# A change to a kernel

A Trainium2 kernel in Tile for eight cores. Each change is traced through the code before it is run; then its result is given, and at the end why.

## The inputs

From the reference program:

~~~python
kernel_name = 'mk_vit_tower_cls_d1_tok_img1024_r4_96278c'
~~~

The reference program's inputs, by name, type and shape, before any split over the cores:

~~~text
x: bfloat16 [64, 3, 96, 96]
cls_tok: bfloat16 [1, 1, 256]
L0_tok_W_lin: bfloat16 [256, 768]
L0_tok_b_lin: bfloat16 [256]
L0_tok_class_token: bfloat16 [1, 1, 256]
L0_tok_position_embeddings: bfloat16 [1, 37, 256]
L0_attn_w_qkv: bfloat16 [768, 256]
L0_attn_w_proj: bfloat16 [256, 256]
L0_attn_b_proj: bfloat16 [256]
L0_attn_w_dwc: bfloat16 [256, 3]
L0_attn_b_dwc: bfloat16 [256]
L0_ffn_gate_w: bfloat16 [8, 256]
L0_ffn_gate_b: bfloat16 [8]
L0_ffn_rms_w: bfloat16 [8]
L0_ffn_w1: bfloat16 [8, 256, 512]
L0_ffn_b1: bfloat16 [8, 512]
L0_ffn_w2: bfloat16 [8, 512, 256]
L0_ffn_b2: bfloat16 [8, 256]
~~~

## The kernel

This version passes the check below.

~~~python
import numpy as np
import ml_dtypes
from contextlib import ExitStack
from concourse import mybir
BF = mybir.dt.bfloat16
F32 = mybir.dt.float32
ALU = mybir.AluOpType
ACTF = mybir.ActivationFunctionType
AX = mybir.AxisListType
NG = 2
GI = 4
NT = 38
GT = GI * NT
TT = 76
D = 256
E = 8
H = 512
def input_shard_spec():
    return {"x": (("core_a", "core_b", "hbm"), None, None, None)}
def const_table():
    t = np.zeros((128, 344), np.float32)
    t[:, 0:128] = np.eye(128)
    t[:, 128:136] = np.kron(np.eye(8), np.ones((16, 1)))
    t[:, 136:264] = np.kron(np.eye(8), np.ones((16, 16)))
    t[0:NT, 264] = 1
    t[64:64 + NT, 265] = 1
    sel = np.zeros((40, 2, NT), np.float32)
    sel[0, :, 0] = 1
    sel[1, :, 1] = 1
    for j in range(1, NT):
        sel[j + 1, :, j] = 1
    sel[39, :, 2:] = 1
    t[0:40, 266:342] = sel.reshape(40, TT)
    return t.astype(ml_dtypes.bfloat16)
def kernel(tc, ins, outs):
    nc = tc.nc
    out = outs[0]
    with ExitStack() as ctx:
        cst = ctx.enter_context(tc.sbuf_pool(name="cst", bufs=1))
        gp = ctx.enter_context(tc.sbuf_pool(name="gp", bufs=2))
        wk = ctx.enter_context(tc.sbuf_pool(name="wk", bufs=4))
        php = ctx.enter_context(tc.psum_pool(name="php", bufs=2))
        pf = ctx.enter_context(tc.psum_pool(name="pf", bufs=3))
        pe = ctx.enter_context(tc.psum_pool(name="pe", bufs=2))
        py = ctx.enter_context(tc.psum_pool(name="py", bufs=1))
        x_rows = ins["x"].rearrange("i c (h p) w -> (i c h) (p w)", p=16)
        xs = [cst.tile([72, 1536], BF, name=f"xs{g}") for g in range(NG)]
        ct = cst.tile([128, 344], BF, name="ct")
        wlin = cst.tile([128, 2, 768], BF, name="wlin")
        wqkv = cst.tile([128, 6, D], BF, name="wqkv")
        wproj = cst.tile([128, 2, D], BF, name="wproj")
        crow = cst.tile([40, D], BF, name="crow")
        ctd = nc.inline_tensor(const_table(), name="const_table")
        nc.sync.dma_start(out=xs[0][:], in_=x_rows[0:72, :])
        nc.scalar.dma_start(out=ct[:], in_=ctd[:, :])
        nc.scalar.dma_start(out=wlin[:], in_=ins["L0_tok_W_lin"].rearrange("(a p) f -> p a f", p=128))
        nc.sync.dma_start(out=crow[0:1, :], in_=ins["cls_tok"].rearrange("a b d -> (a b) d"))
        nc.sync.dma_start(out=crow[1:2, :], in_=ins["L0_tok_class_token"].rearrange("a b d -> (a b) d"))
        nc.gpsimd.dma_start(out=crow[2:39, :], in_=ins["L0_tok_position_embeddings"].rearrange("a b d -> (a b) d"))
        nc.gpsimd.dma_start(out=crow[39:40, :], in_=ins["L0_tok_b_lin"].rearrange("(a d) -> a d", a=1))
        nc.sync.dma_start(out=wqkv[:], in_=ins["L0_attn_w_qkv"].rearrange("(a p) f -> p a f", p=128))
        nc.sync.dma_start(out=xs[1][:], in_=x_rows[72:144, :])
        nc.sync.dma_start(out=wproj[:], in_=ins["L0_attn_w_proj"].rearrange("(a p) f -> p a f", p=128))
        ident, hb8, bm, par, sel = ct[:, 0:128], ct[:, 128:136], ct[:, 136:264], ct[:, 264:266], ct[0:40, 266:342]
        nc.scalar.preload_act_table(ACTF.Gelu)
        mhalf = cst.tile([128, 2], F32, name="mhalf")
        ebase = cst.tile([128, 2, 8], F32, name="ebase")
        ones = cst.tile([128, 128], BF, name="ones")
        zero = cst.tile([128, 128], BF, name="zero")
        nc.vector.memset(zero[:], 0.0)
        nc.vector.memset(ones[:], 1.0)
        nc.vector.memset(mhalf[:], -0.5)
        eps6 = cst.tile([128, 1], F32, name="eps6")
        nc.vector.memset(eps6[:], 1e-6)
        nc.vector.memset(ebase[:], float(np.e))
        warm = cst.tile([128, 2], F32, name="warm")
        nc.gpsimd.tensor_tensor(warm[:], ebase[:, 0, 0:2], mhalf[:], ALU.pow)
        wdwc = cst.tile([128, 2, 3], BF, name="wdwc")
        bdwc = cst.tile([128, 2], BF, name="bdwc")
        bproj = cst.tile([1, D], BF, name="bproj")
        gatew = cst.tile([8, D], BF, name="gatew")
        gateb = cst.tile([1, 8], BF, name="gateb")
        rmsw = cst.tile([1, 8], BF, name="rmsw")
        b1r = cst.tile([8, H], BF, name="b1r")
        b2r = cst.tile([8, D], BF, name="b2r")
        with nc.allow_non_contiguous_dma("small parameter columns"):
            nc.gpsimd.dma_start(out=wdwc[:], in_=ins["L0_attn_w_dwc"].rearrange("(a p) t -> p a t", p=128))
            nc.gpsimd.dma_start(out=bdwc[:], in_=ins["L0_attn_b_dwc"].rearrange("(a p) -> p a", p=128))
        nc.gpsimd.dma_start(out=bproj[:], in_=ins["L0_attn_b_proj"].rearrange("(a d) -> a d", a=1))
        nc.gpsimd.dma_start(out=b1r[:], in_=ins["L0_ffn_b1"][:, :])
        nc.gpsimd.dma_start(out=b2r[:], in_=ins["L0_ffn_b2"][:, :])
        nc.gpsimd.dma_start(out=gatew[:], in_=ins["L0_ffn_gate_w"][:, :])
        nc.gpsimd.dma_start(out=gateb[:], in_=ins["L0_ffn_gate_b"].rearrange("(a d) -> a d", a=1))
        nc.gpsimd.dma_start(out=rmsw[:], in_=ins["L0_ffn_rms_w"].rearrange("(a d) -> a d", a=1))
        w1 = [cst.tile([128, 2, H], BF, name=f"w1_{e}") for e in range(E)]
        w2 = [cst.tile([128, 4, D], BF, name=f"w2_{e}") for e in range(E)]
        for e in range(E):
            nc.sync.dma_start(out=w1[e][:], in_=ins["L0_ffn_w1"][e].rearrange("(p a) h -> p a h", a=2))
            nc.sync.dma_start(out=w2[e][:], in_=ins["L0_ffn_w2"][e].rearrange("(p a) d -> p a d", a=4))
        xT = [cst.tile([128, 6, GI, NT], BF, name=f"xT{g}") for g in range(NG)]
        xhT = [cst.tile([128, 2, GI, 64], BF, name=f"xhT{g}") for g in range(NG)]
        k3 = [cst.tile([128, 2, GI, 64], BF, name=f"k3{g}") for g in range(NG)]
        aL = [cst.tile([128, 2, GI, NT], BF, name=f"aL{g}") for g in range(NG)]
        aR = [cst.tile([128, 2, GI, NT], BF, name=f"aR{g}") for g in range(NG)]
        for g in range(NG):
            nc.vector.memset(xT[g][:, :, :, 0:2], 0.0)
        for g in range(NG):
            nc.gpsimd.memset(xhT[g][:, :, :, NT:64], 0.0)
            nc.gpsimd.memset(k3[g][:, :, :, NT:64], 1.0)
            nc.gpsimd.memset(aL[g][:], 0.0)
            nc.gpsimd.memset(aR[g][:], 0.0)
        wlT = cst.tile([128, 6, D], BF, name="wlT")
        wqT = cst.tile([128, 2, 768], BF, name="wqT")
        wpT = cst.tile([128, 2, D], BF, name="wpT")
        wpj = cst.tile([128, 3, 2, D], BF, name="wpj")
        taps = cst.tile([128, 2, 3], F32, name="taps")
        pconst = cst.tile([1, D], BF, name="pconst")
        gT = cst.tile([128, 2, 8], BF, name="gT")
        b1T = cst.tile([128, 4, 8], F32, name="b1T")
        rws = cst.tile([128, 8], F32, name="rws")
        S = [dict() for _ in range(NG)]
        def ps(shape, dt, name, tag):
            return (pe if tag == "pe" else pf).tile(shape, dt, name=name, tag=tag)
        def prep_lin():
            for c3 in range(2):
                wp = pe.tile([128, 3, D], BF, name="wp", tag="pe")
                for k in range(3):
                    for a in range(2):
                        ck = c3 + 2 * k
                        nc.tensor.transpose(wp[:, k, a * 128:(a + 1) * 128], wlin[:, a, ck * 128:(ck + 1) * 128], ident)
                wl = wlT[:].rearrange("p (k c) d -> p c k d", c=2)
                nc.scalar.copy(wl[:, c3], wp[:])
        def prep_qkv():
            for o0 in (2, 4, 0):
                wp = pe.tile([128, 2, D], BF, name="wp", tag="pe")
                for cc in range(2):
                    for o in range(2):
                        nc.tensor.transpose(wp[:, cc, o * 128:(o + 1) * 128],
                                            wqkv[:, o0 + o, cc * 128:(cc + 1) * 128], ident)
                nc.scalar.copy(wqT[:, :, o0 * 128:(o0 + 2) * 128], wp[:])
        def prep_proj():
            nc.gpsimd.tensor_copy(taps[:], wdwc[:])
            nc.gpsimd.tensor_scalar_add(taps[:, :, 1:2], taps[:, :, 1:2], 1.0)
            wp = pe.tile([128, 2, D], BF, name="wp", tag="pe")
            for cc in range(2):
                for o in range(2):
                    nc.tensor.transpose(wp[:, cc, o * 128:(o + 1) * 128], wproj[:, o, cc * 128:(cc + 1) * 128], ident)
            nc.scalar.copy(wpT[:], wp[:])
            for j in range(3):
                for cc in range(2):
                    if j == 1:
                        nc.scalar.activation(wpj[:, j, cc, :], wp[:, cc, :], ACTF.Copy, scale=taps[:, cc, j:j + 1])
                    else:
                        nc.gpsimd.tensor_scalar_mul(wpj[:, j, cc, :], wpT[:, cc, :], taps[:, cc, j:j + 1])
            crp = pe.tile([1, D], F32, name="crp", tag="pe")
            for cc in range(2):
                nc.tensor.matmul(crp[:], bdwc[:, cc:cc + 1], wpT[:, cc, :], start=(cc == 0), stop=False)
            nc.tensor.matmul(crp[:], ones[0:1, 0:1], bproj[:], start=False, stop=True)
            nc.scalar.copy(pconst[:], crp[:])
        def prep_small():
            sp = pf.tile([128, 6, 8], BF, name="sp", tag="pf")
            gv = gatew[:].rearrange("e (p a) -> e a p", a=2)
            bv = b1r[:].rearrange("e (p a) -> e a p", a=4)
            for a in range(2):
                nc.tensor.transpose(sp[:, a, :], gv[:, a, :], ident[0:8, 0:8])
            for a in range(4):
                nc.tensor.transpose(sp[:, 2 + a, :], bv[:, a, :], ident[0:8, 0:8])
            nc.scalar.copy(b1T[:], sp[:, 2:6, :])
            nc.scalar.copy(gT[:], sp[:, 0:2, :])
            rwp = pf.tile([128, 8], F32, name="rwp", tag="pf")
            nc.tensor.matmul(rwp[:], ones[0:1, :], rmsw[:], start=True, stop=True)
            nc.scalar.copy(rws[:], rwp[:])
        def layernorm(g, dst):
            h = S[g]["h"]
            st = wk.tile([TT, 2, 6], F32, name="st")
            mv = wk.tile([TT, 2, 2], F32, name="mv")
            ve = wk.tile([TT, 2], F32, name="ve")
            rs = wk.tile([TT, 2], F32, name="rs")
            nm = wk.tile([TT, 2], F32, name="nm")
            for i in range(2):
                nc.vector.bn_stats(st[:, i], h[:, i, :])
            for i in range(2):
                nc.vector.bn_aggr(mv[:, i], st[:, i])
            nc.vector.tensor_scalar_add(ve[:], mv[:, :, 1], 1e-5)
            nc.gpsimd.tensor_tensor(rs[:], ve[:], mhalf[0:TT, :], ALU.pow)
            nc.vector.scalar_tensor_tensor(nm[:], mv[:, :, 0], -1.0, rs[:], ALU.mult, ALU.mult)
            nc.scalar.activation(dst[:, 0, :], h[:, 0, :], ACTF.Identity, bias=nm[:, 0:1], scale=rs[:, 0:1])
            if g == 0:
                nc.vector.tensor_scalar(dst[:, 1, :], h[:, 1, :], mv[:, 1, 0:1], rs[:, 1:2], ALU.subtract, ALU.mult)
            else:
                nc.scalar.activation(dst[:, 1, :], h[:, 1, :], ACTF.Identity, bias=nm[:, 1:2], scale=rs[:, 1:2])
        def front(g):
            A = g == 0
            t1 = "pe" if A else "pf"
            xq = gp.tile([72, 2, 6, 128], BF, name="xq")
            for half in range(2):
                src = xs[g][:].rearrange("r (p w x) -> r w p x", p=16, w=6)[:, :, half * 8:half * 8 + 8, :]
                (nc.vector if A else nc.gpsimd).tensor_copy(xq[:, half].rearrange("r w (p x) -> r w p x", p=8), src)
            h = php.tile([TT, 2, D], F32, name="h")
            nc.tensor.matmul(h[:], zero[0:1, 0:TT], zero[0:1, 0:1].to_broadcast([1, 2 * D]), start=True, stop=False,
                             skip_group_check=True)
            S[g]["h"] = h
            yield
            for half in range(2):
                xp = pf.tile([128, 6, 72], BF, name="xp", tag="pf")
                for wx in range(6):
                    nc.tensor.transpose(xp[:, wx, :], xq[:, half, wx, :], ident[0:72, 0:72])
                for c in range(3):
                    dst = xT[g][:, c * 2 + half, :, 2:NT].rearrange("p i (h w) -> p i h w", h=6)
                    srcp = xp[:].rearrange("p w (i c h) -> p c i h w", i=GI, c=3)[:, c]
                    if c == 1 or g == 1:
                        nc.scalar.copy(dst, srcp)
                    else:
                        nc.vector.tensor_copy(dst, srcp)
            yield
            xTf = xT[g][:].rearrange("p k i t -> p k (i t)")
            for half in range(2):
                for i in range(2):
                    for k in (half, half + 2, half + 4):
                        nc.tensor.matmul(h[:, i, :], xTf[:, k, i * TT:(i + 1) * TT], wlT[:, k, :], start=False,
                                         stop=False, skip_group_check=True)
            for i in range(2):
                nc.tensor.matmul(h[:, i, :], sel, crow[:], start=False, stop=True, skip_group_check=True)
            yield
            xh = gp.tile([TT, 2, D], BF, name="xh")
            layernorm(g, xh)
            yield
            lnT = ps([128, 2, GT], BF, "lnT", t1)
            for i in range(2):
                for cc in range(2):
                    nc.tensor.transpose(lnT[:, cc, i * TT:(i + 1) * TT], xh[:, i, cc * 128:(cc + 1) * 128],
                                        ident[0:TT, 0:TT])
            for i in range(2):
                (nc.vector.tensor_copy if i == 0 and A else nc.scalar.copy)(
                    xhT[g][:, :, 2 * i:2 * i + 2, 0:NT],
                    lnT[:, :, i * TT:(i + 1) * TT].rearrange("p c (i t) -> p c i t", t=NT))
            yield
            kp = ps([128, 2, GT], F32, "kp", t1)
            for hf in range(2):
                for cc in range(2):
                    nc.tensor.matmul(kp[:, hf, :], wqT[:, cc, 256 + hf * 128:256 + (hf + 1) * 128],
                                     xhT[g][:, cc, :, 0:NT], start=(cc == 0), stop=(cc == 1))
            k1 = gp.tile([128, 2, GT], BF, name="k1")
            k2 = gp.tile([128, 2, GT], BF, name="k2")
            nc.scalar.activation(k1[:], kp[:], ACTF.Relu)
            nc.scalar.activation(k2[:], k1[:], ACTF.Square, bias=eps6[:, 0:1])
            nc.vector.scalar_tensor_tensor(k3[g][:, :, :, 0:NT].rearrange("p c i t -> p (c i) t"),
                                           k1[:].rearrange("p c (i t) -> p (c i) t", t=NT), 1e-6,
                                           k2[:].rearrange("p c (i t) -> p (c i) t", t=NT), ALU.add, ALU.mult)
            vp = pf.tile([128, 2, D], F32, name="vp", tag="pf")
            for pr in range(2):
                for cc in range(2):
                    nc.tensor.matmul(vp[:, pr, :], xhT[g][:, cc, 2 * pr:2 * pr + 2, :].rearrange("p i t -> p (i t)"),
                                     wqT[:, cc, 512:768], start=(cc == 0), stop=(cc == 1))
            vS = gp.tile([128, 2, D], BF, name="vS")
            nc.scalar.copy(vS[:], vp[:])
            yield
            qp = pf.tile([128, 2, GT], F32, name="qp", tag="pf")
            for hf in range(2):
                for cc in range(2):
                    nc.tensor.matmul(qp[:, hf, :], wqT[:, cc, hf * 128:(hf + 1) * 128],
                                     xhT[g][:, cc, :, 0:NT], start=(cc == 0), stop=(cc == 1))
            q1 = gp.tile([128, 2, GT], BF, name="q1")
            q2 = gp.tile([128, 2, GT], BF, name="q2")
            q3 = gp.tile([128, 2, GT], BF, name="q3")
            nc.scalar.activation(q1[:], qp[:], ACTF.Relu)
            nc.gpsimd.tensor_scalar_add(q1[:], q1[:], 1e-6)
            nc.gpsimd.tensor_tensor(q2[:], q1[:], q1[:], ALU.mult)
            nc.gpsimd.tensor_tensor(q3[:], q2[:], q1[:], ALU.mult)
            yield
            kn = gp.tile([128, 2, 2, 128], BF, name="kn")
            for pr in range(2):
                tp = ps([128, 2, 136], F32, "tp", t1)
                for hf in range(2):
                    nc.tensor.matmul(tp[:, hf, :], k3[g][:, hf, 2 * pr:2 * pr + 2, :].rearrange("p i t -> p (i t)"),
                                     ct[:, 0:136], start=True, stop=True)
                rk = wk.tile([128, 2, 8], F32, name="rk")
                nc.vector.reciprocal(rk[:], tp[:, :, 128:136])
                nc.vector.tensor_tensor(kn[:, pr].rearrange("p c (h d) -> p c h d", d=16),
                                        tp[:, :, 0:128].rearrange("p c (h d) -> p c h d", d=16),
                                        rk[:].unsqueeze(3).to_broadcast([128, 2, 8, 16]), ALU.mult)
            yield
            ksp = pf.tile([128, 2, 2, 2], F32, name="ksp", tag="pf")
            for pr in range(2):
                for hf in range(2):
                    nc.tensor.matmul(ksp[:, hf, pr, :], kn[:, pr, hf, :], par, start=True, stop=True)
            ks = gp.tile([128, 2, GI], F32, name="ks")
            nc.vector.tensor_scalar_add(ks[:], ksp[:].rearrange("p c a b -> p c (a b)"), 1e-6)
            kvm = gp.tile([128, 2, 4, 128], BF, name="kvm")
            for pa in range(2):
                b = pa * 64
                kvp = ps([128, 4, 128], F32, "kvp", t1)
                for pr in range(2):
                    for hf in range(2):
                        nc.tensor.matmul(kvp[:, pr * 2 + hf, :], kn[b:b + NT, pr, hf, :],
                                         vS[b:b + NT, pr, hf * 128:(hf + 1) * 128], start=True, stop=True)
                nc.vector.tensor_tensor(kvm[:, pa], kvp[:], bm.unsqueeze(1).to_broadcast([128, 4, 128]), ALU.mult)
            yield
            qk = gp.tile([128, 2, GT], BF, name="qk")
            nc.vector.tensor_tensor(qk[:].rearrange("p c (i t) -> p (c i) t", t=NT),
                                    q3[:].rearrange("p c (i t) -> p (c i) t", t=NT),
                                    ks[:].rearrange("p c i -> p (c i)").unsqueeze(2).to_broadcast([128, 2 * GI, NT]),
                                    ALU.mult)
            dn = pf.tile([TT, 2, 16], F32, name="dn", tag="pf")
            for i in range(2):
                for hf in range(2):
                    nc.tensor.matmul(dn[:, i, hf * 8:hf * 8 + 8], qk[:, hf, i * TT:(i + 1) * TT], hb8, start=True,
                                     stop=True)
            zr = wk.tile([TT, 2, 16], F32, name="zr")
            zE = gp.tile([TT, 2, D], BF, name="zE")
            nc.vector.reciprocal(zr[:], dn[:])
            nc.gpsimd.tensor_copy(zE[:].rearrange("p i (h d) -> p (i h) d", d=16),
                                  zr[:].rearrange("p i h -> p (i h)").unsqueeze(2).to_broadcast([TT, 32, 16]))
            op = ps([128, 2, GT], F32, "op", t1)
            for hf in range(2):
                for im in range(GI):
                    nc.tensor.matmul(op[:, hf, im * NT:(im + 1) * NT], kvm[:, im % 2, (im // 2) * 2 + hf, :],
                                     q3[:, hf, im * NT:(im + 1) * NT], start=True, stop=True)
            oS = gp.tile([128, 2, GT], F32, name="oS")
            nc.scalar.copy(oS[:], op[:])
            zp = pf.tile([128, 2, GT], BF, name="zp", tag="pf")
            for i in range(2):
                for hf in range(2):
                    nc.tensor.transpose(zp[:, hf, i * TT:(i + 1) * TT], zE[:, i, hf * 128:(hf + 1) * 128],
                                        ident[0:TT, 0:TT])
            yield
            att = gp.tile([128, 2, GT], BF, name="att")
            for hf in range(2):
                nc.vector.tensor_tensor(att[:, hf], oS[:, hf], zp[:, hf], ALU.mult)
            a4 = att[:].rearrange("p c (i t) -> p c i t", t=NT)
            for hf in range(2):
                nc.scalar.copy(aL[g][:, hf, :, 1:NT], a4[:, hf, :, 0:NT - 1])
                nc.gpsimd.tensor_copy(aR[g][:, hf, :, 0:NT - 1], a4[:, hf, :, 1:NT])
            yield
            for i in range(2):
                nc.tensor.matmul(h[:, i, :], ones[0:1, 0:TT], pconst[:], start=False, stop=False, skip_group_check=True)
            parts = (att[:], aL[g][:].rearrange("p c i t -> p c (i t)"), aR[g][:].rearrange("p c i t -> p c (i t)"))
            for hf in range(2):
                for j, part in ((1, parts[0]), (0, parts[1]), (2, parts[2])):
                    for i in range(2):
                        nc.tensor.matmul(h[:, i, :], part[:, hf, i * TT:(i + 1) * TT], wpj[:, j, hf, :], start=False,
                                         stop=(hf == 1 and j == 2), skip_group_check=True)
            yield
            xh2 = gp.tile([TT, 2, D], BF, name="xh2")
            x2T = gp.tile([128, 2, GT], BF, name="x2T")
            S[g]["x2T"] = x2T
            layernorm(g, xh2)
            yield
            lnT2 = ps([128, 2, GT], BF, "lnT2", t1)
            for i in range(2):
                for cc in range(2):
                    nc.tensor.transpose(lnT2[:, cc, i * TT:(i + 1) * TT],
                                        xh2[:, i, :].rearrange("t (p a) -> t a p", a=2)[:, cc, :], ident[0:TT, 0:TT])
                (nc.vector.tensor_copy if i or not A else nc.scalar.copy)(
                    x2T[:, :, i * TT:(i + 1) * TT], lnT2[:, :, i * TT:(i + 1) * TT])
        def gate(g):
            h1 = gp.tile([TT, 2, D], F32, name="h1")
            nc.vector.tensor_copy(h1[:], S[g]["h"][:])
            S[g]["h1"] = h1
            x2T = S[g]["x2T"]
            lgp = pf.tile([TT, 2, 8], F32, name="lgp", tag="pf")
            for i in range(2):
                nc.tensor.matmul(lgp[:, i, :], ones[0:1, 0:TT], gateb[:], start=True, stop=False)
                for cc in range(2):
                    nc.tensor.matmul(lgp[:, i, :], x2T[:, cc, i * TT:(i + 1) * TT], gT[:, cc, :], start=False,
                                     stop=(cc == 1))
            lg = gp.tile([TT, 2, 8], F32, name="lg")
            lr = gp.tile([TT, 2, 8], F32, name="lr")
            ms = gp.tile([TT, 2], F32, name="ms")
            mx = gp.tile([TT, 2], F32, name="mx")
            ng = gp.tile([TT, 2], F32, name="ng")
            bc = [TT, 2, 8]
            nc.vector.tensor_copy(lg[:], lgp[:])
            nc.vector.tensor_tensor(lr[:], lg[:], lg[:], ALU.mult)
            nc.vector.tensor_reduce(ms[:], lr[:], AX.X, ALU.add)
            nc.vector.tensor_scalar(ms[:], ms[:], 0.125, 1.1920929e-07, ALU.mult, ALU.add)
            nc.gpsimd.tensor_tensor(ms[:], ms[:], mhalf[0:TT, :], ALU.pow)
            nc.vector.tensor_tensor(lg[:], lg[:], rws[0:TT, :].unsqueeze(1).to_broadcast(bc), ALU.mult)
            nc.vector.tensor_tensor(lr[:], lg[:], ms[:].unsqueeze(2).to_broadcast(bc), ALU.mult)
            nc.vector.tensor_reduce(mx[:], lr[:], AX.X, ALU.max)
            nc.vector.tensor_tensor(lr[:], lr[:], mx[:].unsqueeze(2).to_broadcast(bc), ALU.subtract)
            nc.vector.tensor_scalar(lr[:], lr[:], 2.0, None, ALU.mult)
            nc.gpsimd.tensor_tensor(lr[:], ebase[0:TT], lr[:], ALU.pow)
            nc.vector.tensor_reduce(ng[:], lr[:], AX.X, ALU.add)
            nc.vector.tensor_scalar(ng[:], ng[:], 1e-6, 1.0, ALU.mult, ALU.add)
            nc.vector.reciprocal(ng[:], ng[:])
            S[g]["ng"] = ng
        def experts(g):
            x2T = S[g]["x2T"]
            yp = py.tile([128, 2, GT], F32, name="yp")
            nc.tensor.matmul(yp[:], zero[0:1, :], ones[0:1, 0:1].to_broadcast([1, 2 * GT]), start=True, stop=False,
                             skip_group_check=True)
            for a in range(2):
                nc.tensor.matmul(yp[:, a, :], b2r[:, a * 128:(a + 1) * 128], ones[0:8, 0:1].to_broadcast([8, GT]),
                                 start=False, stop=False, skip_group_check=True)
            pend = []
            def second(e, hc, ht):
                for j in range(2):
                    for a in range(2):
                        nc.tensor.matmul(yp[:, a, :], w2[e][:, hc + j, a * 128:(a + 1) * 128], ht[:, j, :],
                                         start=False, stop=(e == E - 1 and hc + j == 3), skip_group_check=True)
            for e in range(E):
                w1v = w1[e][:].rearrange("p a (h c) -> p a c h", c=4)
                for hc in (0, 2):
                    fp = pe.tile([128, 2, GT], F32, name="fp", tag="pe")
                    ht = wk.tile([128, 2, GT], BF, name="ht", bufs=6)
                    for j in range(2):
                        for cc in range(2):
                            nc.tensor.matmul(fp[:, j, :], w1v[:, cc, hc + j, :], x2T[:, cc, :], start=(cc == 0),
                                             stop=(cc == 1))
                    for j in range(2):
                        nc.scalar.activation(ht[:, j, :], fp[:, j, :], ACTF.Gelu, bias=b1T[:, hc + j, e:e + 1])
                    pend.append((e, hc, ht))
                    if len(pend) > 2:
                        second(*pend.pop(0))
            for p in pend:
                second(*p)
            S[g]["yp"] = yp
        every = [cst.tile([TT, 8, 2, D], BF, name=f"every{g}") for g in range(NG)]
        of = out.rearrange("(r i) t d -> r (i t) d", r=8)
        def combine(g):
            yp, ng, h1 = S[g]["yp"], S[g]["ng"], S[g]["h1"]
            yS = gp.tile([128, 2, GT], BF, name="yS")
            nc.scalar.copy(yS[:, 0, :], yp[:, 0, :])
            nc.vector.tensor_copy(yS[:, 1, :], yp[:, 1, :])
            o = gp.tile([TT, 2, D], BF, name="o")
            tp = pf.tile([TT, 2, D], BF, name="tpo", tag="pf")
            for i in range(2):
                for a in range(2):
                    nc.tensor.transpose(tp[:, i, a * 128:(a + 1) * 128], yS[:, a, i * TT:(i + 1) * TT], ident)
                nc.vector.scalar_tensor_tensor(o[:, i, :], tp[:, i, :], ng[:, i:i + 1], h1[:, i, :], ALU.mult, ALU.add)
            with tc.collective(replica_groups=[list(range(8))], shared_outs=[every[g][:]], sems=1) as cc:
                (recv,) = cc.sems
                inc = cc.remote_dma_broadcast_einops(every[g][:], o[:], remote_sem=recv, repeat="R p i f -> S p R i f")
                cc.wait_inc(recv, inc, acquire=[every[g][:]])
            for i in range(2):
                t0 = g * GT + i * TT
                nc.sync.dma_start(out=of[:, t0:t0 + TT, :].rearrange("r p d -> p r d"), in_=every[g][:, :, i, :])
        fa, fb = front(0), front(1)
        def step(f, n=1):
            for _ in range(n):
                next(f, None)
        step(fa)
        prep_lin()
        step(fa, 2)
        prep_qkv()
        step(fa)
        step(fb, 2)
        step(fa)
        prep_proj()
        step(fa)
        step(fb)
        step(fa, 2)
        step(fb)
        for _ in range(10):
            step(fa)
            step(fb)
        step(fb, 10)
        prep_small()
        gate(0)
        experts(0)
        gate(1)
        combine(0)
        experts(1)
        combine(1)
~~~

## The check

Each version is built for the chip and then run in the instruction-level simulator with its race detector on. The run must end, and the outputs must be finite and agree with the reference within bounds. A version can fail by a data race, a semaphore race, a deadlock, NaN or inf, wrong values, a read of memory that it has not written, or a refusal by the build. The simulator fills memory that was never written with NaN and refuses most reads of bytes that still belong to an earlier tile. Tile gives a tile its slot at its first write; tiles of one tag take their slots in the order in which the code first writes them, while other ready work may be reordered; a deadlock over slots is found when the kernel is built.

## Change 1, to the kernel above

~~~diff
--- before.py
+++ after.py
@@ -7,6 +7,7 @@
 ALU = mybir.AluOpType
 ACTF = mybir.ActivationFunctionType
 AX = mybir.AxisListType
+ET = mybir.EngineType
 NG = 2
 GI = 4
 NT = 38
@@ -170,19 +171,23 @@
             rwp = pf.tile([128, 8], F32, name="rwp", tag="pf")
             nc.tensor.matmul(rwp[:], ones[0:1, :], rmsw[:], start=True, stop=True)
             nc.scalar.copy(rws[:], rwp[:])
-        def layernorm(g, dst):
+        def ln_stats(g):
             h = S[g]["h"]
             st = wk.tile([TT, 2, 6], F32, name="st")
             mv = wk.tile([TT, 2, 2], F32, name="mv")
             ve = wk.tile([TT, 2], F32, name="ve")
             rs = wk.tile([TT, 2], F32, name="rs")
-            nm = wk.tile([TT, 2], F32, name="nm")
             for i in range(2):
                 nc.vector.bn_stats(st[:, i], h[:, i, :])
             for i in range(2):
                 nc.vector.bn_aggr(mv[:, i], st[:, i])
             nc.vector.tensor_scalar_add(ve[:], mv[:, :, 1], 1e-5)
             nc.gpsimd.tensor_tensor(rs[:], ve[:], mhalf[0:TT, :], ALU.pow)
+            S[g]["ln"] = (mv, rs)
+        def ln_apply(g, dst):
+            h = S[g]["h"]
+            mv, rs = S[g]["ln"]
+            nm = wk.tile([TT, 2], F32, name="nm")
             nc.vector.scalar_tensor_tensor(nm[:], mv[:, :, 0], -1.0, rs[:], ALU.mult, ALU.mult)
             nc.scalar.activation(dst[:, 0, :], h[:, 0, :], ACTF.Identity, bias=nm[:, 0:1], scale=rs[:, 0:1])
             if g == 0:
@@ -212,7 +217,7 @@
                         nc.scalar.copy(dst, srcp)
                     else:
                         nc.vector.tensor_copy(dst, srcp)
-            yield
+                yield
             xTf = xT[g][:].rearrange("p k i t -> p k (i t)")
             for half in range(2):
                 for i in range(2):
@@ -223,7 +228,9 @@
                 nc.tensor.matmul(h[:, i, :], sel, crow[:], start=False, stop=True, skip_group_check=True)
             yield
             xh = gp.tile([TT, 2, D], BF, name="xh")
-            layernorm(g, xh)
+            ln_stats(g)
+            yield
+            ln_apply(g, xh)
             yield
             lnT = ps([128, 2, GT], BF, "lnT", t1)
             for i in range(2):
@@ -244,29 +251,27 @@
             k2 = gp.tile([128, 2, GT], BF, name="k2")
             nc.scalar.activation(k1[:], kp[:], ACTF.Relu)
             nc.scalar.activation(k2[:], k1[:], ACTF.Square, bias=eps6[:, 0:1])
+            vp = pf.tile([128, 2, D], F32, name="vp", tag="pf")
+            for pr in range(2):
+                for cc in range(2):
+                    nc.tensor.matmul(vp[:, pr, :], xhT[g][:, cc, 2 * pr:2 * pr + 2, :].rearrange("p i t -> p (i t)"),
+                                     wqT[:, cc, 512:768], start=(cc == 0), stop=(cc == 1))
+            qp = pf.tile([128, 2, GT], F32, name="qp", tag="pf")
+            for hf in range(2):
+                for cc in range(2):
+                    nc.tensor.matmul(qp[:, hf, :], wqT[:, cc, hf * 128:(hf + 1) * 128],
+                                     xhT[g][:, cc, :, 0:NT], start=(cc == 0), stop=(cc == 1))
+            yield
             nc.vector.scalar_tensor_tensor(k3[g][:, :, :, 0:NT].rearrange("p c i t -> p (c i) t"),
                                            k1[:].rearrange("p c (i t) -> p (c i) t", t=NT), 1e-6,
                                            k2[:].rearrange("p c (i t) -> p (c i) t", t=NT), ALU.add, ALU.mult)
-            vp = pf.tile([128, 2, D], F32, name="vp", tag="pf")
-            for pr in range(2):
-                for cc in range(2):
-                    nc.tensor.matmul(vp[:, pr, :], xhT[g][:, cc, 2 * pr:2 * pr + 2, :].rearrange("p i t -> p (i t)"),
-                                     wqT[:, cc, 512:768], start=(cc == 0), stop=(cc == 1))
             vS = gp.tile([128, 2, D], BF, name="vS")
             nc.scalar.copy(vS[:], vp[:])
-            yield
-            qp = pf.tile([128, 2, GT], F32, name="qp", tag="pf")
-            for hf in range(2):
-                for cc in range(2):
-                    nc.tensor.matmul(qp[:, hf, :], wqT[:, cc, hf * 128:(hf + 1) * 128],
-                                     xhT[g][:, cc, :, 0:NT], start=(cc == 0), stop=(cc == 1))
             q1 = gp.tile([128, 2, GT], BF, name="q1")
             q2 = gp.tile([128, 2, GT], BF, name="q2")
             q3 = gp.tile([128, 2, GT], BF, name="q3")
             nc.scalar.activation(q1[:], qp[:], ACTF.Relu)
-            nc.gpsimd.tensor_scalar_add(q1[:], q1[:], 1e-6)
-            nc.gpsimd.tensor_tensor(q2[:], q1[:], q1[:], ALU.mult)
-            nc.gpsimd.tensor_tensor(q3[:], q2[:], q1[:], ALU.mult)
+            nc.scalar.activation(q2[:], q1[:], ACTF.Square, bias=eps6[:, 0:1])
             yield
             kn = gp.tile([128, 2, 2, 128], BF, name="kn")
             for pr in range(2):
@@ -279,6 +284,7 @@
                 nc.vector.tensor_tensor(kn[:, pr].rearrange("p c (h d) -> p c h d", d=16),
                                         tp[:, :, 0:128].rearrange("p c (h d) -> p c h d", d=16),
                                         rk[:].unsqueeze(3).to_broadcast([128, 2, 8, 16]), ALU.mult)
+            nc.vector.scalar_tensor_tensor(q3[:], q1[:], 1e-6, q2[:], ALU.add, ALU.mult)
             yield
             ksp = pf.tile([128, 2, 2, 2], F32, name="ksp", tag="pf")
             for pr in range(2):
@@ -306,18 +312,19 @@
                 for hf in range(2):
                     nc.tensor.matmul(dn[:, i, hf * 8:hf * 8 + 8], qk[:, hf, i * TT:(i + 1) * TT], hb8, start=True,
                                      stop=True)
+            op = ps([128, 2, GT], F32, "op", t1)
+            for hf in range(2):
+                for im in range(GI):
+                    nc.tensor.matmul(op[:, hf, im * NT:(im + 1) * NT], kvm[:, im % 2, (im // 2) * 2 + hf, :],
+                                     q3[:, hf, im * NT:(im + 1) * NT], start=True, stop=True)
+            oS = gp.tile([128, 2, GT], F32, name="oS")
+            nc.scalar.copy(oS[:], op[:])
             zr = wk.tile([TT, 2, 16], F32, name="zr")
             zE = gp.tile([TT, 2, D], BF, name="zE")
             nc.vector.reciprocal(zr[:], dn[:])
             nc.gpsimd.tensor_copy(zE[:].rearrange("p i (h d) -> p (i h) d", d=16),
                                   zr[:].rearrange("p i h -> p (i h)").unsqueeze(2).to_broadcast([TT, 32, 16]))
-            op = ps([128, 2, GT], F32, "op", t1)
-            for hf in range(2):
-                for im in range(GI):
-                    nc.tensor.matmul(op[:, hf, im * NT:(im + 1) * NT], kvm[:, im % 2, (im // 2) * 2 + hf, :],
-                                     q3[:, hf, im * NT:(im + 1) * NT], start=True, stop=True)
-            oS = gp.tile([128, 2, GT], F32, name="oS")
-            nc.scalar.copy(oS[:], op[:])
+            yield
             zp = pf.tile([128, 2, GT], BF, name="zp", tag="pf")
             for i in range(2):
                 for hf in range(2):
@@ -344,7 +351,9 @@
             xh2 = gp.tile([TT, 2, D], BF, name="xh2")
             x2T = gp.tile([128, 2, GT], BF, name="x2T")
             S[g]["x2T"] = x2T
-            layernorm(g, xh2)
+            ln_stats(g)
+            yield
+            ln_apply(g, xh2)
             yield
             lnT2 = ps([128, 2, GT], BF, "lnT2", t1)
             for i in range(2):
@@ -387,9 +396,10 @@
             S[g]["ng"] = ng
         def experts(g):
             x2T = S[g]["x2T"]
-            yp = py.tile([128, 2, GT], F32, name="yp")
+            yp = (py if g == 0 else pf).tile([128, 2, GT], F32, name="yp", tag=("py" if g == 0 else "pf"))
             nc.tensor.matmul(yp[:], zero[0:1, :], ones[0:1, 0:1].to_broadcast([1, 2 * GT]), start=True, stop=False,
                              skip_group_check=True)
+            S[g]["yp"] = yp
             for a in range(2):
                 nc.tensor.matmul(yp[:, a, :], b2r[:, a * 128:(a + 1) * 128], ones[0:8, 0:1].to_broadcast([8, GT]),
                                  start=False, stop=False, skip_group_check=True)
@@ -413,9 +423,9 @@
                     pend.append((e, hc, ht))
                     if len(pend) > 2:
                         second(*pend.pop(0))
+                    yield
             for p in pend:
                 second(*p)
-            S[g]["yp"] = yp
         every = [cst.tile([TT, 8, 2, D], BF, name=f"every{g}") for g in range(NG)]
         of = out.rearrange("(r i) t d -> r (i t) d", r=8)
         def combine(g):
@@ -440,26 +450,38 @@
         def step(f, n=1):
             for _ in range(n):
                 next(f, None)
-        step(fa)
-        prep_lin()
-        step(fa, 2)
-        prep_qkv()
-        step(fa)
-        step(fb, 2)
-        step(fa)
-        prep_proj()
-        step(fa)
-        step(fb)
-        step(fa, 2)
-        step(fb)
-        for _ in range(10):
+        with tc.manual_schedule(engines={ET.PE, ET.Activation, ET.DVE, ET.Pool}):
             step(fa)
+            prep_lin()
+            step(fa, 2)
+            step(fa)
+            prep_qkv()
             step(fb)
-        step(fb, 10)
-        prep_small()
-        gate(0)
-        experts(0)
-        gate(1)
-        combine(0)
-        experts(1)
-        combine(1)
+            step(fa)
+            step(fb, 2)
+            step(fa)
+            step(fa)
+            prep_proj()
+            step(fb)
+            for _ in range(11):
+                step(fa)
+                step(fb)
+            ea, eb = experts(0), experts(1)
+            prep_small()
+            step(fa, 9)
+            for k in range(16):
+                step(ea)
+                if k % 2 == 1:
+                    step(fb)
+                if k == 12:
+                    gate(0)
+            step(ea)
+            step(fb, 9)
+            for k in range(16):
+                step(eb)
+                if k == 1:
+                    combine(0)
+                if k == 6:
+                    gate(1)
+            step(eb)
+            combine(1)
~~~

### Trace

1. Hunks in order.
- `ET = mybir.EngineType` is a new name.
- `layernorm` splits into `ln_stats` (tags `st`, `mv`, `ve`, `rs` in `wk`, four slots each) and `ln_apply` (tag `nm`). `mv` and `rs` pass through `S[g]["ln"]`.
- `front`: the yield moves inside `for half`, and yields are added between stats and apply (twice) and before `zp`.
- `vp` and `qp` matmuls move before a yield, while `k3`, `vS`, `q1` move after it. `q2` becomes a ScalarE Square, and `q3` a VectorE op after the `kn` loop.
- `op`/`oS` move before `zr`/`zE`.
- `experts` becomes a generator. `yp` of group 1 moves to tag `pf`, and `S[g]["yp"]` is set early.
- The driver is a new interleaving inside `tc.manual_schedule` over four engines.

2. The steps of the new `front`, numbered by yield: 1 `xq` and zero matmul of `h`; 2 and 3 the `xp` halves; 4 linear matmuls; 5 stats; 6 apply; 7 `lnT`; 8 `kp`, `vp`, `qp`; 9 `k3`, `vS`, `q1`, `q2`; 10 `tp`, `kn`, `q3`; 11 `ksp`, `kvp`; 12 `qk`, `dn`, `op`, `zE`; 13 `zp`; 14 `att`, `aL`, `aR`; 15 projection; 16 stats; 17 apply; 18 `lnT2`.
The driver gives: a1, prep_lin, a2, a3, a4, prep_qkv, b1, a5, b2, b3, a6, a7, prep_proj, b4. The loop of 11 then gives a8 b5, a9 b6, a10 b7, a11 b8, a12 b9, a13 b10, a14 b11, a15 b12, a16 b13, a17 b14, a18 b15.
Then prep_small, with `step(fa, 9)` finding an ended generator, which `next(f, None)` tolerates. In the `ea` loop, b16 is at k=1, b17 at k=3 and b18 at k=5.

3. Is anything read before it is written in this order? `wlT` is complete before a4 and b4. `wqT` is complete before a8. `wpj` and `pconst` come from prep_proj, before a15. `gT`, `b1T`, `rws` come from prep_small, before `ea` and `gate(0)`. `x2T` of group 0 is written at a18, before the first `step(ea)`; that of group 1 at b18, before `eb`. `k3` is written in step 9 and read in step 10; `q3` is written in step 10 and read in 12; `vS` is written in 9 and read in 11. `S[0]["ng"]` and `h1` come from `gate(0)` at k=12, before `combine(0)` in the `eb` loop. `gate(1)` at k=6 precedes `combine(1)`. All closed.

4. Can fixed engine order plus PSUM slots form a cycle? Banks: `php` 2 + `pf` 3 + `pe` 2 + `py` 1 = 8, the whole PSUM.
Tag `pf`, three slots. The `xp` tiles are consumed within their step. a8 leaves `vp`, `qp` (two held), with only b5 and nothing of `pf` before a9 reads both. b7 `lnT` and a11 `ksp` are consumed at once. b8 writes `kp`, `vp`, `qp`: three slots, and `kp` is read by the Relu in the same step. a12 then writes `dn`, which can take the slot of `kp`. Its last reader, `nc.scalar.activation(k1[:], kp[:], ACTF.Relu)`, is ahead of it in the text and depends on nothing later. b9 reads `vp`, `qp`. So this tightest point closes.

5. Next: a13 writes `zp`, held until a14. Between them b10 needs two `tp` tiles, which fit the other two slots. a14 releases `zp` before b11 writes `ksp` and two `kvp`. b12 takes `dn` and `op`: `op` is read by `oS`, `dn` by the reciprocal, both inside the step. b13 holds `zp` until b14, with no `pf` tile between. Even strict rotation of slots meets no tile whose reader lies later in the text.

6. Tag `pe`, two slots: prep tiles, `lnT`, `kp`, `tp`, `kvp`, `op`, `lnT2` of group 0, then `fp`. `crp` is copied before a8. b16 to b18 take `pf`, as `t1` is "pf" for g=1. `fp` of trip k+2 waits for the Gelu of trip k, which is earlier. `pend` holds at most three `ht` tiles against `bufs=6`. In trip 0 nothing is popped; in trip 2 the length is three and (0,0) is popped; the seventeenth `step(ea)` drains the last two. Closed.

7. `yp` of group 1 sits in `pf` from the first `step(eb)` to `combine(1)`. Uses beside it: `tpo` at k=1, `lgp` at k=6, then `tpo` in `combine(1)`. With rotation this last `tpo` is the fourth and wants the slot of `yp`. Its first write is the transpose of `yS`, and both `yp` readers (`nc.scalar.copy(yS[:, 0, :], ...)` and the vector copy) precede it. No cycle. `yp` of group 0 stays in `py` and is complete after `step(ea)`. The size is 2·152·4 = 1216 bytes, inside one bank.

8. SBUF tags: `st`, `mv`, `ve`, `rs`, `nm` get four tiles in the whole kernel against four slots, so `mv` and `rs` survive the yields. `rk` has four tiles also. Each `gp` tag is written once per group against two slots. No reuse hazard from longer lifetimes.

9. Arithmetic of the new `q3`: earlier (relu + 1e-6) cubed. Now `q2` = (q1 + eps6)², as ScalarE applies scale and bias before the function, and `q3` = (q1 + 1e-6)·q2. The same function, with one rounding fewer. At relu = 0 it gives 1e-18, representable in bf16, so `dn` stays nonzero. `eps6` is [128,1] F32 and was memset earlier. Operands are SBUF on both engines, all starting at partition 0.

10. Accumulation: `vp` and `qp` groups are opened and closed one after another on TensorE, each in its own bank. `h` keeps its bank with one `start=True` matmul, and `yp` in `pf` likewise; the Trainium skill's PSUM page says a first matmul clears only bits in its own bank and quadrants. Other tiles opening in `pf` use other banks, so interleaving `tpo` or `lgp` with `yp` clears nothing of it.

11. Does a fixed order drop the semaphores between engines? `with tc.manual_schedule(engines={...})` fixes order; nothing printed turns off dependency tracking. DVE and ACT reads of one bank (`ln_apply` of group 0, `combine`) therefore stay serialized as same-bank accesses.

12. The collective now lies inside the block. All cores run the same text: `combine(0)` at k=1 of `eb`, `combine(1)` last. `every[0]` and `every[1]` are separate and each has its own semaphore. If a wait sits on Pool, `gate(1)`'s pow waits for peers that need nothing from it. How the builder places the collective's instructions in a manual block is not printed, and the verdict does not rest on it.

13. Weighing: the riskiest new accesses are `dn` at a12 after b8 filled `pf`, and `yp` of group 1 in `pf`. The first closes by the Relu of `kp` standing earlier, the second by both copies to `yS` preceding `tpo`. Residual risk is the collective inside the manual block. The forecast is a pass.

Verdict before the run: it passes the check (chance of passing: 82 in 100).

### Result

The version passed the check.

## Why change 1 passed

A near version deadlocked:

~~~text
concourse.bass_interp.DeadlockException: Deadlock detected!
Tile yp_901 (needed by I-902, InstMatmult from kernel.py::400) is waiting for a slot of tag 'yp' (without tag= or offset=, a tile's tag is its name) of pool 'py' (bufs=1); all of that tag's slots are held by yp_654.
If the tiles on a line above must be live at the same time, raise bufs= for their tag or give some of them another tag.
Core 0, ins I-903, InstMatmult from kernel.py::404 deadlocked waiting for instruction I-902, InstMatmult from kernel.py::400 to start in instruction I-903
[cut]
~~~

From that version to this one:

~~~diff
--- before.py
+++ after.py
@@ -397,5 +397,5 @@
         def experts(g):
             x2T = S[g]["x2T"]
-            yp = py.tile([128, 2, GT], F32, name="yp")
+            yp = (py if g == 0 else pf).tile([128, 2, GT], F32, name="yp", tag=("py" if g == 0 else "pf"))
             nc.tensor.matmul(yp[:], zero[0:1, :], ones[0:1, 0:1].to_broadcast([1, 2 * GT]), start=True, stop=False,
                              skip_group_check=True)
~~~

The most fragile place is the second accumulator. In the driver, `step(eb)` at k=0 writes group 1's `yp` before `combine(0)` at k=1 reads group 0's. The `experts` line puts group 1 in `pf` (three slots) and leaves group 0 alone in `py` (one slot), so both can be live at once. By then the earlier `pf` tiles have readers that stand earlier in the text.

The near version allocated both from `py`. Its message says `yp_901`, needed by matmul I-902, waits for the only slot of tag `yp`, held by `yp_654`. The likely cycle is this. `combine(0)`'s `nc.scalar.copy(yS[:, 0, :], yp[:, 0, :])`, which must run before the slot is free, stands behind the k=0 Gelus in the ScalarE order that `tc.manual_schedule` fixes. Those Gelus need `fp` matmuls, which stand behind I-902 on TensorE. The message names the slot and I-903 waiting for I-902; the ScalarE part is read from the code.

The deciding rule, from the message and the code: when all slots of its tag are held, a tile waits until a holder's readers are done, and with a fixed order those readers may not depend on work behind the new first write. The kernel before the change put `combine(0)` ahead of `experts(1)`, so `bufs=1` sufficed.

On a chip. No chip run of this version is shown, and a pass in the simulator leaves that open.

The trace in hindsight. The forecast was right. Step 7 came nearest: it followed group 1's `yp` in `pf` and rightly counted the last `tpo` as fourth against three slots. It never set the first `step(eb)` against `combine(0)` for the `py` slot, so step 13's "both copies to `yS` preceding `tpo`" closes a smaller risk than the one the line removes. Step 6's "b16 to b18 take `pf`" is false: only b18 does, for `lnT2`; b16 and b17 take no PSUM tile. Step 11 rested on a guess about `tc.manual_schedule`, which the clean run supports in the simulator. Of step 12's doubt about a wait on Pool, the part about `cc.wait_inc` is settled: by default it holds no engine, and later accesses of `every[g]` are ordered behind it.

To carry over. When a change interleaves two groups under a fixed engine order, list for each PSUM tag the new tile's first write and the old tile's last reader. If the write comes first in the text, check that the two have separate slots.
